# A change to a kernel

A Trainium2 kernel in raw Bass. Each change is traced through the code before it is run; then its result is given, and at the end why.

## The inputs

The reference program's inputs, by name, type and shape:

~~~text
x: float32 [8, 512, 256]
ctx_1024: float32 [8, 512, 256]
mask_1x1xSxS2_bk0: bool [1, 1, 512, 512]
L0_attn_Wq_down: float32 [256, 1024]
L0_attn_Wk_down: float32 [256, 1024]
L0_attn_Wv_down: float32 [256, 1024]
L0_attn_Wq_up_c: float32 [64, 8]
L0_attn_Wq_up_e: float32 [64, 8]
L0_attn_Wk_up_c: float32 [64, 8]
L0_attn_Wk_up_e: float32 [64, 8]
L0_attn_Wv_up: float32 [64, 16]
L0_attn_Wc: float32 [256, 256]
L0_xattn_w_q: float32 [256, 256]
L0_xattn_b_q: float32 [256]
L0_xattn_w_k: float32 [256, 256]
L0_xattn_b_k: float32 [256]
L0_xattn_w_v: float32 [256, 256]
L0_xattn_b_v: float32 [256]
L0_xattn_w_o: float32 [256, 256]
L0_xattn_b_o: float32 [256]
L0_ffn_router_w: float32 [256, 8]
L0_ffn_router_b: float32 [8]
L0_ffn_w1: float32 [8, 256, 1024]
L0_ffn_b1: float32 [8, 1024]
L0_ffn_w2: float32 [8, 1024, 256]
L0_ffn_b2: float32 [8, 256]
~~~

## The kernel

This version passes the check below. Parts that the changes do not touch are left out, as marked.

~~~python
import concourse.bass as bass
from concourse import mybir
from contextlib import ExitStack
F32 = mybir.dt.float32
F32R = mybir.dt.float32r
BF16 = mybir.dt.bfloat16
I32 = mybir.dt.int32
U8 = mybir.dt.uint8
ALU = mybir.AluOpType
ACT = mybir.ActivationFunctionType
AX = mybir.AxisListType
P = 128
B, S, C = 8, 512, 256
H, DH = 16, 16
LAT = 64
TT = S // P
KT = C // P
GROUPS, GH = 4, 4
PAIRS = H // 2
TURNS = 2 * B
NG = TURNS * GROUPS
SPAN = 16 * GROUPS
KEY_ROW = 3
SHIFT_ROW = 63
P1_ROWS = 63
ST_ROWS = 64
VW = DH + 1
VROW = H * VW + 16
BIG = float(2 ** 30)
EPS = 1e-5
E_N, DFF, CAP = 8, 1024, 512
NT = B * TT
NTOK = B * S
ROW = C + E_N
AHEAD = 13
ORDER = {"pv": 0, "st": 1, "p1": 2}
M_KINDS = ("xt", "qk", "v", "mt", "og", "ot", "y", "xt3", "lg")
def is_cross(t):
    return t >= B
def turned_by_vector(s):
    return s[0] == "qk" and s[1] == 0 and s[3] == 1
def pooled(s):
    return s[0] == "qk" and (not is_cross(s[1]) or s[2] == 0) and not turned_by_vector(s)
def high_first(s):
    return s[0] in ("xt", "ot") or (s[0] == "qk" and is_cross(s[1]) and s[2] == 1)
def program():
    at = {}
    def put(u, *step):
        at.setdefault(u, []).append(step)
# ... lines 50 to 66 left out
        far, near, own, after = (SPAN * (t + i) for i in (-2, -1, 0, 1))
# ... lines 68 to 92 left out
    base = SPAN * (B - 2)
# ... lines 94 to 103 left out
    place = {}
# ... lines 105 to 108 left out
STEPS = program()
M = ordinals(STEPS, lambda s: s[0] in M_KINDS)
HI = ordinals(STEPS, high_first)
PO = ordinals(STEPS, pooled)
def attention(nc, x_in, x1, x_out, table, dram, ident, identb, logits):
    ctx = ExitStack()
    with ctx:
        def sb(n, shape, dt):
            return ctx.enter_context(nc.sbuf_tensor(n, shape, dt))
        def sem(n):
            return ctx.enter_context(nc.semaphore(n))
# ... lines 120 to 158 left out
        up = sb("up", [P, 3, 32], F32)
        vary = sb("vary", [1, 1], I32)
        zero = sb("zero", [P, 1], F32)
# ... lines 162 to 166 left out
        ones = room[:, 7168:7232].bitcast(BF16)
# ... lines 168 to 173 left out
        ps_p1 = ctx.enter_context(nc.psum_tensor("ps_p1", [P, 3, S], F32))
        ps_st = ctx.enter_context(nc.psum_tensor("ps_st", [P, 2, S], F32))
        ps_o = ctx.enter_context(nc.psum_tensor("ps_o", [P, S], F32))
        ps_m = ctx.enter_context(nc.psum_tensor("ps_m", [P, 2, S], F32))
# ... lines 178 to 206 left out
        dve_chain = sem("dve_chain")
# ... lines 208 to 227 left out
        STACK_DMAS = 12
        MASK_LINKS = 8
        x_v = [a.rearrange("(b t p) c -> b p t c", b=B, p=P) for a in (x_in, x1, x_out, table)]
        key_dram = nc.dram_tensor("key_mask", [1, S], F32).ap()
        def width(g, kt):
            return 0 if is_cross(g // GROUPS) else kt * P
        def keys_of(g, qt):
            return S if is_cross(g // GROUPS) else (qt + 1) * P
        def p1_tile(n):
            return n % 2, n // 2 % TT, n // 8
        def m_bank(s):
            return ps_m[:, M[s] % 2, :]
        turned = [ps_st[:, 0, :], ps_st[:, 1, :], ps_o[:, :]]
        def head_order(w):
            return w.rearrange("p (r d j) -> p r d j", r=2, d=DH)
        def head_from(bank):
            return bank.rearrange("p (j r d) -> p r d j", r=2, d=DH)
# ... lines 245 to 361 left out
            def link(ins):
                chain[0] += 1
                ins.then_inc(pool_chain, 1)
                pool.wait_ge(pool_chain, chain[0])
# ... lines 366 to 703 left out
        def _(dve):
            chain = [0]
            def link(ins):
                chain[0] += 1
                ins.then_inc(dve_chain, 1)
                dve.wait_ge(dve_chain, chain[0])
            links = [0]
            def mask_link(ins, waits=True):
                links[0] += 1
                ins.then_inc(mask_chain, 1)
                if waits:
                    dve.wait_ge(mask_chain, links[0])
# ... lines 716 to 859 left out
            nc.vector.tensor_tensor(out=wo[:, 1, :, :], in0=wc_raw.rearrange("p (a c) -> p a c", a=KT),
                                    in1=wo[:, 0, :, :].bitcast(F32), op=ALU.subtract).then_inc(prep_lo, 1)
            dve.wait_ge(mask_mm, 1)
            nc.vector.tensor_scalar(out=some_key[:, :], in0=ps_st[:, 1, :], scalar1=1.0, scalar2=None, op0=ALU.min)
# ... lines 864 to 874 left out
            mask_link(nc.vector.tensor_copy(key_mask, ps_st[0:1, 1, :]), False)
            dve.wait_ge(small_loaded, 80)
            run(STEPS[third:])
def mixture(nc, out, table, logits, dram, ident):
    ctx = ExitStack()
    with ctx:
        def sb(n, shape, dt):
            return ctx.enter_context(nc.sbuf_tensor(f"moe_{n}", shape, dt))
        def sem(n):
            return ctx.enter_context(nc.semaphore(f"moe_{n}"))
        FT = DFF // P
        CT = CAP // P
        HI, LO = 32, 16
        BITS, UNROLL = 30, 6
        SC = E_N * NT
        top = sb("top", [P, NT], F32)
        tot = sb("tot", [P, NT], F32)
        score = sb("score", [P, E_N, NT], F32)
        bit = sb("bit", [P, 2, E_N], I32)
        thr = sb("thr", [P, E_N], I32)
        cand = sb("cand", [P, E_N], I32)
        won = sb("won", [P, E_N], I32)
        ge = sb("ge", [P, E_N, NT], BF16)
        cnt = sb("cnt", [P, E_N], BF16)
        above = sb("above", [P, E_N, NT], BF16)
        tied = sb("tied", [P, E_N, NT], BF16)
        need = sb("need", [P, E_N], F32)
        scan = sb("scan", [P, SC], F32)
        restart = sb("restart", [P, E_N, NT], F32)
        rank = sb("rank", [P, SC], F32)
        picked = sb("picked", [P, E_N, NT], BF16)
        place = sb("place", [P, E_N, NT], I32)
        place_hi = sb("place_hi", [P, E_N, NT], I32)
        place_lo = sb("place_lo", [P, E_N, NT], I32)
        ones = sb("ones", [P, P], BF16)
        before = sb("before", [P, P], BF16)
        iota = sb("iota", [P, HI], I32)
        tile_no = sb("tile_no", [P, NT], I32)
        part_no = sb("part_no", [P, 1], F32)
        part_i = sb("part_i", [P, 1], I32)
        hot_hi = sb("hot_hi", [P, 2, NT, HI], BF16)
        hot_lo = sb("hot_lo", [P, 2, NT, LO], BF16)
        hot_id = sb("hot_id", [P, 2, NT, 2, LO], BF16)
        id_part = sb("id_part", [HI, 2, LO], F32)
        id_tok = sb("id_tok", [HI, E_N, LO], I32)
        ids = sb("ids", [P, E_N, CT], I32)
        w1r = sb("w1r", [P, 2, KT, DFF], F32)
        w2r = sb("w2r", [P, 2, FT, C], F32)
# ... lines 923 to 934 left out
        ps_a = ctx.enter_context(nc.psum_tensor("moe_ps_a", [P, 2, S], F32))
        ps_h = ctx.enter_context(nc.psum_tensor("moe_ps_h", [P, 2, S], F32))
        ps_y = ctx.enter_context(nc.psum_tensor("moe_ps_y", [P, CT, S], F32))
# ... lines 938 to 940 left out
        dve_chain = sem("dve_chain")
        scores_stored = sem("scores_stored")
        scored = sem("scored")
        exp_in = sem("exp_in")
        exp_out = sem("exp_out")
        cnt_ready = sem("cnt_ready")
        cnt_sum = sem("cnt_sum")
        pre_in = sem("pre_in")
        pre_out = sem("pre_out")
        hot_ready = sem("hot_ready")
        id_sum = sem("id_sum")
        id_ready = sem("id_ready")
        ids_moved = sem("ids_moved")
        gathered = [sem(f"gathered_{q}") for q in range(2)]
        w_loaded = [sem(f"w_loaded_{q}") for q in range(2)]
        w_high = sem("w_high")
        w_low = sem("w_low")
# ... lines 958 to 971 left out
        def _(sp):
            sp.dma_start(b1[:, :, :], dram["b1"]).then_inc(in_loaded, 16)
            sp.dma_start(b2[:, :, :], dram["b2"].partition_broadcast(P)).then_inc(in_loaded, 16)
            def weights(e):
                q = e % 2
                if e >= 2:
                    sp.wait_ge(w_high, 4 * (e - 1))
                    sp.wait_ge(w_low, 4 * (e - 1))
                sp.dma_start(w1r[:, q, :, :], dram["w1"][e].rearrange("(k p) f -> p k f", p=P)).then_inc(w_loaded[q], 16)
                sp.dma_start(w2r[:, q, :, :], dram["w2"][e].rearrange("(k p) f -> p k f", p=P)).then_inc(w_loaded[q], 16)
            def listed(e):
                sp.wait_ge(id_ready, e + 1)
                sp.dma_start(ids[:, e, :], id_tok[:, e, :]).then_inc(ids_moved, 16)
                sp.wait_ge(ids_moved, 16 * (e + 1))
            weights(0)
            weights(1)
            sp.wait_ge(scored, 1)
            with nc.allow_non_contiguous_dma(reason="8 scores of a row"):
                sp.dma_start(table.rearrange("(t p) c -> p t c", p=P)[:, :, C:C + E_N], logits[:, :, :]).then_inc(scores_stored, 16)
            listed(0)
            listed(1)
            for e in range(2, E_N):
                weights(e)
                listed(e)
        @block.gpsimd
        def _(pool):
            n = 0
            for op in (
                lambda: nc.gpsimd.memset(ones[:, :], 1.0),
                lambda: nc.gpsimd.memset(before[:, :], 1.0),
                lambda: nc.gpsimd.affine_select(out=before[:, :], in_=before[:, :], compare_op=ALU.is_gt, fill=0.0,
                                                base=0, pattern=[[1, P]], channel_multiplier=-1),
                lambda: nc.gpsimd.iota(iota[:, :], pattern=[[1, HI]], base=0, channel_multiplier=0),
                lambda: nc.gpsimd.iota(tile_no[:, :], pattern=[[1, NT]], base=0, channel_multiplier=0),
                lambda: nc.gpsimd.iota(part_i[:, :], pattern=[[1, 1]], base=0, channel_multiplier=1),
                lambda: nc.gpsimd.tensor_copy(part_no[:, :], part_i[:, :]),
                lambda: nc.gpsimd.memset(restart[:, :, :], 1.0),
                lambda: nc.gpsimd.memset(restart[:, :, 0:1], 0.0),
            ):
                n += 1
                op().then_inc(pool_chain, 1)
                pool.wait_ge(pool_chain, n)
            pool.sem_inc(consts, 1)
            def gather(e):
                q = e % 2
                pool.wait_ge(ids_moved, 16 * (e + 1))
                if e >= 2:
                    pool.wait_ge(t_ready, KT * (e - 1))
                    pool.wait_ge(own_kept, e - 1)
                for c in range(CT):
                    nc.gpsimd.indirect_dma_start(out=tok[:, q, c, :], out_offset=None, in_=table[:, :],
                                                 in_offset=bass.IndirectOffsetOnAxis(ap=ids[:, e, c:c + 1], axis=0)
                                                 ).then_inc(gathered[q], 16)
            def scatter(e):
                if e > 0:
                    pool.wait_ge(scattered, 16 * CT * e)
                for c in range(CT):
                    pool.wait_ge(weighted, CT * e + (c + 1))
                    nc.gpsimd.indirect_dma_start(out=out[:, :], out_offset=bass.IndirectOffsetOnAxis(ap=ids[:, e, c:c + 1], axis=0),
                                                 in_=part[:, e % 2, c, :], in_offset=None, compute_op=ALU.add).then_inc(scattered, 16)
            pool.wait_ge(scores_stored, 16)
            gather(0)
            gather(1)
            for e in range(E_N):
                if e + 2 < E_N:
                    gather(e + 2)
                scatter(e)
            pool.wait_ge(scattered, 16 * CT * E_N)
        @block.tensor
        def _(pe):
            pe.wait_ge(consts, 1)
            def totals(k):
                pe.wait_ge(cnt_ready, k)
                nc.tensor.matmul(ps_h[:, 0, 0:E_N], ones[:, :], cnt[:, :], start=True, stop=True).then_inc(cnt_sum, 1)
            with pe.Fori(0, BITS // UNROLL) as i:
                for u in range(UNROLL):
                    totals(i * UNROLL + (u + 1))
            totals(BITS + 1)
            for k, flags in ((1, tied), (2, picked)):
                pe.wait_ge(pre_in, k)
                nc.tensor.matmul(ps_a[:, 0, 0:SC], before[:, :], flags[:, :, :].rearrange("p e t -> p (e t)"), start=True, stop=True)
                nc.tensor.matmul(ps_a[:, 1, 0:SC], ones[:, :], flags[:, :, :].rearrange("p e t -> p (e t)"),
                                 start=True, stop=True).then_inc(pre_out, 1)
            def list_ids(e):
                q = e % 2
                pe.wait_ge(hot_ready, e + 1)
                if e > 0:
                    pe.wait_ge(id_ready, e)
                if e >= 2:
                    pe.wait_ge(t_free, KT * (e - 1))
                for t in range(NT):
                    last = nc.tensor.matmul(ps_a[0:HI, 0, 0:2 * LO], hot_hi[:, q, t, :], hot_id[:, q, t, :, :].rearrange("p a b -> p (a b)"),
                                            start=(t == 0), stop=(t == NT - 1))
                last.then_inc(id_sum, 1)
            def turn_tokens(e, k):
                q = e % 2
                pe.wait_ge(gathered[q], 16 * CT * (e // 2 + 1))
                if k == 0:
                    pe.wait_ge(id_ready, min(e + 2, E_N))
                if e > 0:
                    pe.wait_ge(t_free, KT * (e - 1) + k + 1)
                for c in range(CT):
                    last = nc.tensor.transpose(ps_a[:, k, c * P:(c + 1) * P], tok[:, q, c, k * P:(k + 1) * P], ident[:, :])
                last.then_inc(t_ready, 1)
            def hidden(e, ft):
                q, i = e % 2, e * FT + ft
                if i >= 2:
                    pe.wait_ge(relu_done, i - 1)
                    pe.wait_ge(hid_high, i - 1)
                n = 0
                for k in range(KT):
                    for wp, xp in ((0, tok_h), (0, tok_l), (1, tok_h)):
                        last = nc.tensor.matmul(ps_h[:, i % 2, :], w1[:, q, wp, k, ft * P:(ft + 1) * P], xp[:, q, k, :],
                                                start=(n == 0), stop=(n == 3 * KT - 1))
                        n += 1
                last.then_inc(g_ready, 1)
            def result(e, ft):
                q, i = e % 2, e * FT + ft
                pe.wait_ge(hid_low, i + 1)
                if ft == 0 and e > 0:
                    pe.wait_ge(y_free, e)
                for c in range(CT):
                    at = slice(c * P, (c + 1) * P)
                    for n, (xp, wp) in enumerate(((hid_h, 0), (hid_h, 1), (hid_l, 0))):
                        last = nc.tensor.matmul(ps_y[:, c, 0:C], xp[:, i % 4, at], w2[:, q, wp, ft, :],
                                                start=(ft == 0 and n == 0), stop=(ft == FT - 1 and n == 2))
                last.then_inc(y_ready, 1)
            list_ids(0)
            list_ids(1)
            for k in range(KT):
                turn_tokens(0, k)
            for e in range(E_N):
                pe.wait_ge(w_low, 4 * (e + 1))
                pe.wait_ge(t_free, KT * (e + 1))
                for ft in range(FT):
                    hidden(e, ft)
                    if ft >= 2:
                        result(e, ft - 2)
                    if e + 2 < E_N and ft == 2:
                        list_ids(e + 2)
                    if e + 1 < E_N and ft >= FT - KT:
                        turn_tokens(e + 1, ft - (FT - KT))
                result(e, FT - 2)
                result(e, FT - 1)
        @block.scalar
        def _(act):
            act.wait_ge(exp_in, 1)
            nc.scalar.activation(logits[:, :, :], logits[:, :, :], ACT.Exp).then_inc(exp_out, 1)
            def high_w(e, part):
                q = e % 2
                if part == 0:
                    act.wait_ge(w_loaded[q], 32 * (e // 2 + 1))
                    if e >= 2:
                        act.wait_ge(y_ready, FT * (e - 1))
                if part < 2:
                    nc.scalar.activation(w1[:, q, 0, part, :], w1r[:, q, part, :], ACT.Copy).then_inc(w_high, 1)
                else:
                    at = slice((part - 2) * FT // 2, (part - 1) * FT // 2)
                    nc.scalar.activation(w2[:, q, 0, at, :], w2r[:, q, at, :], ACT.Copy).then_inc(w_high, 1)
            def high_tokens(e, k):
                act.wait_ge(t_ready, KT * e + (k + 1))
                nc.scalar.activation(tok_h[:, e % 2, k, :], ps_a[:, k, :], ACT.Copy).then_inc(t_high, 1)
            for part in range(4):
                high_w(0, part)
            act.wait_ge(in_loaded, 32)
            for k in range(KT):
                high_tokens(0, k)
            for e in range(E_N):
                for ft in range(FT):
                    i = e * FT + ft
                    act.wait_ge(g_ready, i + 1)
                    if i >= 2:
                        act.wait_ge(hid_low, i - 1)
                    nc.scalar.activation(relu[:, i % 2, :], ps_h[:, i % 2, :], ACT.Relu, bias=b1[:, e, ft:ft + 1]).then_inc(relu_done, 1)
                    if i >= 4:
                        act.wait_ge(y_ready, i - 3)
                    nc.scalar.activation(hid_h[:, i % 4, :], ps_h[:, i % 2, :], ACT.Relu, bias=b1[:, e, ft:ft + 1]).then_inc(hid_high, 1)
                    if e + 1 < E_N and 1 <= ft <= 4:
                        high_w(e + 1, ft - 1)
                    if e + 1 < E_N and ft >= FT - KT:
                        high_tokens(e + 1, ft - (FT - KT))
        @block.vector
        def _(dve):
            n = [0]
            def link(ins):
                n[0] += 1
                ins.then_inc(dve_chain, 1)
                dve.wait_ge(dve_chain, n[0])
            link(nc.vector.tensor_reduce(top[:, :], logits[:, :, :], AX.X, ALU.max))
            nc.vector.tensor_tensor(out=logits[:, :, :], in0=logits[:, :, :], in1=top[:, :].unsqueeze(2).to_broadcast([P, NT, E_N]),
                                    op=ALU.subtract).then_inc(exp_in, 1)
            dve.wait_ge(exp_out, 1)
            link(nc.vector.tensor_reduce(tot[:, :], logits[:, :, :], AX.X, ALU.add))
            link(nc.vector.reciprocal(tot[:, :], tot[:, :]))
            nc.vector.tensor_tensor(out=logits[:, :, :], in0=logits[:, :, :], in1=tot[:, :].unsqueeze(2).to_broadcast([P, NT, E_N]),
                                    op=ALU.mult).then_inc(scored, 1)
            dve.wait_ge(scored, 1)
            dve.wait_ge(consts, 1)
            nc.vector.memset(bit[:, 0, :], 1 << (BITS - 1))
            nc.vector.memset(cand[:, :], 1 << (BITS - 1))
            link(nc.vector.tensor_copy(score[:, :, :], logits[:, :, :].rearrange("p t e -> p e t")))
            STEPS = 5
            base = n[0]
            def bit_step(k, q, chain):
                done = 0
                def after(ins):
                    nonlocal done
                    done += 1
                    ins.then_inc(dve_chain, 1)
                    dve.wait_ge(dve_chain, chain + done)
                after(nc.vector.tensor_tensor(out=ge[:, :, :], in0=score[:, :, :],
                                              in1=cand[:, :].bitcast(F32).unsqueeze(2).to_broadcast([P, E_N, NT]), op=ALU.is_ge))
                with nc.allow_low_precision("counts up to 32 are exact"):
                    nc.vector.tensor_reduce(cnt[:, :], ge[:, :, :], AX.X, ALU.add).then_inc(cnt_ready, 1)
                nc.vector.tensor_scalar(out=bit[:, 1 - q, :], in0=bit[:, q, :], scalar1=1, scalar2=None,
                                        op0=ALU.logical_shift_right)
                nc.vector.tensor_tensor(out=thr[:, :], in0=cand[:, :], in1=bit[:, q, :], op=ALU.bitwise_xor).then_inc(dve_chain, 1)
                done += 1
                dve.wait_ge(dve_chain, chain + done)
                nc.vector.tensor_tensor(out=thr[:, :], in0=thr[:, :], in1=bit[:, 1 - q, :], op=ALU.bitwise_or).then_inc(dve_chain, 1)
                done += 1
                dve.wait_ge(cnt_sum, k)
                after(nc.vector.scalar_tensor_tensor(out=won[:, :], in0=ps_h[:, 0, 0:E_N], scalar=float(CAP), in1=bit[:, q, :],
                                                     op0=ALU.is_ge, op1=ALU.mult))
                after(nc.vector.tensor_tensor(out=cand[:, :], in0=thr[:, :], in1=won[:, :], op=ALU.bitwise_or))
                assert done == STEPS
            with dve.Fori(0, BITS // UNROLL) as i:
                for u in range(UNROLL):
                    bit_step(i * UNROLL + (u + 1), u % 2, i * (STEPS * UNROLL) + (base + STEPS * u))
            n[0] = base + BITS * STEPS
            def at_thr():
                return cand[:, :].bitcast(F32).unsqueeze(2).to_broadcast([P, E_N, NT])
            link(nc.vector.tensor_tensor(out=above[:, :, :], in0=score[:, :, :], in1=at_thr(), op=ALU.is_gt))
            nc.vector.tensor_tensor(out=tied[:, :, :], in0=score[:, :, :], in1=at_thr(), op=ALU.is_equal).then_inc(pre_in, 1)
            with nc.allow_low_precision("counts up to 32 are exact"):
                nc.vector.tensor_reduce(cnt[:, :], above[:, :, :], AX.X, ALU.add).then_inc(cnt_ready, 1)
            dve.wait_ge(cnt_sum, BITS + 1)
            link(nc.vector.tensor_scalar(out=need[:, :], in0=ps_h[:, 0, 0:E_N], scalar1=-1.0, scalar2=float(CAP), op0=ALU.mult, op1=ALU.add))
            def ranks(k):
                dve.wait_ge(pre_out, k)
                link(nc.vector.tensor_tensor_scan(out=scan[:, :], data0=restart[:, :, :].rearrange("p e t -> p (e t)"),
                                                  data1=ps_a[:, 1, 0:SC], initial=0.0, op0=ALU.mult, op1=ALU.add))
                link(nc.vector.tensor_tensor(out=scan[:, :], in0=scan[:, :], in1=ps_a[:, 1, 0:SC], op=ALU.subtract))
                link(nc.vector.tensor_tensor(out=rank[:, :], in0=scan[:, :], in1=ps_a[:, 0, 0:SC], op=ALU.add))
            rank_v = rank[:, :].rearrange("p (e t) -> p e t", e=E_N)
            ranks(1)
            link(nc.vector.tensor_tensor(out=rank_v, in0=rank_v, in1=need[:, :].unsqueeze(2).to_broadcast([P, E_N, NT]), op=ALU.is_lt))
            link(nc.vector.tensor_tensor(out=rank_v, in0=rank_v, in1=tied[:, :, :], op=ALU.mult))
            nc.vector.tensor_tensor(out=picked[:, :, :], in0=rank_v, in1=above[:, :, :], op=ALU.add).then_inc(pre_in, 1)
            dve.wait_ge(pre_in, 2)
            ranks(2)
            link(nc.vector.scalar_tensor_tensor(out=rank_v, in0=rank_v, scalar=1.0, in1=picked[:, :, :], op0=ALU.add, op1=ALU.mult))
            link(nc.vector.tensor_scalar(out=place[:, :, :], in0=rank_v, scalar1=-1.0, scalar2=None, op0=ALU.add))
            link(nc.vector.tensor_scalar(out=place_hi[:, :, :], in0=place[:, :, :], scalar1=4, scalar2=None, op0=ALU.arith_shift_right))
            link(nc.vector.tensor_scalar(out=place_lo[:, :, :], in0=place[:, :, :], scalar1=LO - 1, scalar2=None, op0=ALU.bitwise_and))
            def one_hots(e):
                q = e % 2
                if e >= 2:
                    dve.wait_ge(id_sum, e - 1)
                hi, lo = (v[:, e, :].unsqueeze(2) for v in (place_hi, place_lo))
                nc.vector.tensor_tensor(out=hot_hi[:, q, :, :], in0=hi.to_broadcast([P, NT, HI]),
                                        in1=iota[:, :].unsqueeze(1).to_broadcast([P, NT, HI]), op=ALU.is_equal)
                link(nc.vector.tensor_tensor(out=hot_lo[:, q, :, :], in0=lo.to_broadcast([P, NT, LO]),
                                             in1=iota[:, 0:LO].unsqueeze(1).to_broadcast([P, NT, LO]), op=ALU.is_equal))
                nc.vector.tensor_tensor(out=hot_id[:, q, :, 0, :], in0=hot_lo[:, q, :, :],
                                        in1=tile_no[:, :].unsqueeze(2).to_broadcast([P, NT, LO]), op=ALU.mult)
                nc.vector.tensor_scalar(out=hot_id[:, q, :, 1, :], in0=hot_lo[:, q, :, :], scalar1=part_no[:, 0:1], scalar2=None,
                                        op0=ALU.mult).then_inc(hot_ready, 1)
            def take_ids(e):
                q = e % 2
                dve.wait_ge(id_sum, e + 1)
                link(nc.vector.tensor_copy(id_part[:, q, :], ps_a[0:HI, 0, LO:2 * LO]))
                nc.vector.scalar_tensor_tensor(out=id_tok[:, e, :], in0=ps_a[0:HI, 0, 0:LO], scalar=float(P), in1=id_part[:, q, :],
                                               op0=ALU.mult, op1=ALU.add).then_inc(id_ready, 1)
            def low_w(e, part):
                q = e % 2
                dve.wait_ge(w_high, 4 * e + part + 1)
                if part < 2:
                    out_, raw, hi = w1[:, q, 1, part, :], w1r[:, q, part, :], w1[:, q, 0, part, :]
                else:
                    at = slice((part - 2) * FT // 2, (part - 1) * FT // 2)
                    out_, raw, hi = w2[:, q, 1, at, :], w2r[:, q, at, :], w2[:, q, 0, at, :]
                nc.vector.tensor_tensor(out=out_, in0=raw, in1=hi.bitcast(F32), op=ALU.subtract).then_inc(w_low, 1)
            def low_tokens(e, k):
                dve.wait_ge(t_high, KT * e + (k + 1))
                if k == 0:
                    nc.vector.tensor_copy(own[:, e % 2, :], tok[:, e % 2, :, C + e]).then_inc(own_kept, 1)
                nc.vector.tensor_tensor(out=tok_l[:, e % 2, k, :], in0=ps_a[:, k, :], in1=tok_h[:, e % 2, k, :].bitcast(F32),
                                        op=ALU.subtract).then_inc(t_free, 1)
            dve.wait_ge(in_loaded, 32)
            one_hots(0)
            take_ids(0)
            one_hots(1)
            take_ids(1)
            for part_ in range(4):
                low_w(0, part_)
            for k in range(KT):
                low_tokens(0, k)
            for e in range(E_N):
                for ft in range(FT):
                    i = e * FT + ft
                    dve.wait_ge(relu_done, i + 1)
                    dve.wait_ge(hid_high, i + 1)
                    nc.vector.tensor_tensor(out=hid_l[:, i % 4, :], in0=relu[:, i % 2, :], in1=hid_h[:, i % 4, :].bitcast(F32),
                                            op=ALU.subtract).then_inc(hid_low, 1)
                    if e == 0 and ft == 0:
                        one_hots(2)
                    if e + 3 < E_N and ft == 5:
                        one_hots(e + 3)
                    if e + 2 < E_N and ft == 3:
                        take_ids(e + 2)
                    if e + 1 < E_N and 1 <= ft <= 4:
                        low_w(e + 1, ft - 1)
                    if e + 1 < E_N and ft >= FT - KT:
                        low_tokens(e + 1, ft - (FT - KT))
# ... lines 1287 to 1294 left out
                for c in range(CT):
                    nc.vector.tensor_scalar(out=part[:, e % 2, c, :], in0=part[:, e % 2, c, :], scalar1=own[:, e % 2, c:c + 1],
                                            scalar2=None, op0=ALU.mult).then_inc(weighted, 1)
def layout(inputs):
    import numpy as np
    def arr(k):
        return np.asarray(inputs[k])
# ... lines 1302 to 1329 left out
def decoder_layer(nc, dram, out):
    with ExitStack() as ctx:
        ident = ctx.enter_context(nc.sbuf_tensor("ident", [P, P], F32))
        identb = ctx.enter_context(nc.sbuf_tensor("identb", [P, P], BF16))
        logits = ctx.enter_context(nc.sbuf_tensor("logits", [P, NT, E_N], F32))
        made = ctx.enter_context(nc.semaphore("ident_made"))
        with nc.Block() as block:
            @block.gpsimd
            def _(pool):
                nc.gpsimd.memset(ident[:, :], 0.0).then_inc(made, 1)
                nc.gpsimd.memset(identb[:, :], 0.0).then_inc(made, 1)
                pool.wait_ge(made, 2)
                for t in (ident, identb):
                    nc.gpsimd.affine_select(out=t[:, :], in_=t[:, :], compare_op=ALU.not_equal, fill=1.0, base=0,
                                            pattern=[[-1, P]], channel_multiplier=1).then_inc(made, 1)
                pool.wait_ge(made, 4)
        x1 = nc.dram_tensor("x_after_self", [NTOK, C], F32).ap()
        table = nc.dram_tensor("rows_with_scores", [NTOK, ROW], F32).ap()
        attention(nc, dram["x"], x1, out, table, dram, ident, identb, logits)
        mixture(nc, out, table, logits, dram, ident)
def kernel(**inputs):
    import numpy as np
    import concourse.bacc as bacc
    from concourse.bass_utils import run_bass_kernel_spmd
    nc = bacc.Bacc("TRN2", target_bir_lowering=False, num_devices=1)
    arrays, dram = {}, {}
    for name, a in layout(inputs).items():
        arrays[f"in_{name}_dram"] = a
        dram[name] = nc.dram_tensor(f"in_{name}_dram", a.shape, mybir.dt.from_np(a.dtype), kind="ExternalInput").ap()
    out = nc.dram_tensor("out_dram", [NTOK, C], F32, kind="ExternalOutput").ap()
    decoder_layer(nc, dram, out)
    got = run_bass_kernel_spmd(nc, [arrays], core_ids=[0])
    return np.asarray(got.results[0]["out_dram"]).reshape(B, S, C)
~~~

## The check

Each version is built for the chip and then run in the instruction-level simulator with its race detector on. The run must end, and the outputs must be finite and agree with the reference within bounds. A version can fail by a data race, a semaphore race, a deadlock, NaN or inf, wrong values, a read of memory that it has not written, or a refusal by the build. The simulator fills memory that was never written with NaN and refuses most reads of bytes that still belong to an earlier tile.

## Change 1, to the kernel above

~~~diff
--- before.py
+++ after.py
@@ -875,7 +875,7 @@
             mask_link(nc.vector.tensor_copy(key_mask, ps_st[0:1, 1, :]), False)
             dve.wait_ge(small_loaded, 80)
             run(STEPS[third:])
-def mixture(nc, out, table, logits, dram, ident):
+def mixture(nc, out, table, logits, dram, ident, identb):
     ctx = ExitStack()
     with ctx:
         def sb(n, shape, dt):
@@ -885,29 +885,34 @@
         FT = DFF // P
         CT = CAP // P
         HI, LO = 32, 16
-        BITS, UNROLL = 30, 6
-        SC = E_N * NT
+        BITS = 30
         top = sb("top", [P, NT], F32)
         tot = sb("tot", [P, NT], F32)
-        score = sb("score", [P, E_N, NT], F32)
-        bit = sb("bit", [P, 2, E_N], I32)
-        thr = sb("thr", [P, E_N], I32)
-        cand = sb("cand", [P, E_N], I32)
-        won = sb("won", [P, E_N], I32)
-        ge = sb("ge", [P, E_N, NT], BF16)
-        cnt = sb("cnt", [P, E_N], BF16)
-        above = sb("above", [P, E_N, NT], BF16)
-        tied = sb("tied", [P, E_N, NT], BF16)
-        need = sb("need", [P, E_N], F32)
-        scan = sb("scan", [P, SC], F32)
-        restart = sb("restart", [P, E_N, NT], F32)
-        rank = sb("rank", [P, SC], F32)
-        picked = sb("picked", [P, E_N, NT], BF16)
+        score = sb("score", [P, 2, P], F32)
+        ge = sb("ge", [P, 2, P], BF16)
+        thr = sb("thr", [P, 1], I32)
+        cand = sb("cand", [P, 1], I32)
+        won = sb("won", [P, 1], I32)
+        cnt = sb("cnt", [P, 1], BF16)
+        above = sb("above", [P, 2, P], F32)
+        tied = sb("tied", [P, 2, P], F32)
+        sums = sb("sums", [P, 2, 2], BF16)
+        begins = sb("begins", [P, 2, 2], F32)
+        need = sb("need", [P, 1], F32)
+        up_above = sb("up_above", [P, 2, P], F32)
+        up_tied = sb("up_tied", [P, 2, P], F32)
+        picked = sb("picked", [P, 2, P], F32)
+        rank = sb("rank", [P, 2, P], F32)
         place = sb("place", [P, E_N, NT], I32)
         place_hi = sb("place_hi", [P, E_N, NT], I32)
         place_lo = sb("place_lo", [P, E_N, NT], I32)
-        ones = sb("ones", [P, P], BF16)
+        one = sb("one", [P, P], F32)
         before = sb("before", [P, P], BF16)
+        own_row = sb("own_row", [P, E_N], BF16)
+        same = sb("same", [P, P], BF16)
+        same_before = sb("same_before", [P, P], BF16)
+        spread = sb("spread", [HI, P], F32)
+        quarter = sb("quarter", [P, 4], F32)
         iota = sb("iota", [P, HI], I32)
         tile_no = sb("tile_no", [P, NT], I32)
         part_no = sb("part_no", [P, 1], F32)
@@ -916,7 +921,8 @@
         hot_lo = sb("hot_lo", [P, 2, NT, LO], BF16)
         hot_id = sb("hot_id", [P, 2, NT, 2, LO], BF16)
         id_part = sb("id_part", [HI, 2, LO], F32)
-        id_tok = sb("id_tok", [HI, E_N, LO], I32)
+        id_tok = sb("id_tok", [HI, 2, LO], F32)
+        id_wide = sb("id_wide", [P, 2, LO], F32)
         ids = sb("ids", [P, E_N, CT], I32)
         w1r = sb("w1r", [P, 2, KT, DFF], F32)
         w2r = sb("w2r", [P, 2, FT, C], F32)
@@ -945,12 +951,17 @@
         exp_out = sem("exp_out")
         cnt_ready = sem("cnt_ready")
         cnt_sum = sem("cnt_sum")
-        pre_in = sem("pre_in")
-        pre_out = sem("pre_out")
+        score_turned = sem("score_turned")
+        sums_ready = sem("sums_ready")
+        begins_ready = sem("begins_ready")
+        rank_ready = sem("rank_ready")
+        place_turned = sem("place_turned")
         hot_ready = sem("hot_ready")
         id_sum = sem("id_sum")
         id_ready = sem("id_ready")
-        ids_moved = sem("ids_moved")
+        id_spread = sem("id_spread")
+        ids_ready = sem("ids_ready")
+        gathers_begun = sem("gathers_begun")
         gathered = [sem(f"gathered_{q}") for q in range(2)]
         w_loaded = [sem(f"w_loaded_{q}") for q in range(2)]
         w_high = sem("w_high")
@@ -979,25 +990,18 @@
                     sp.wait_ge(w_low, 4 * (e - 1))
                 sp.dma_start(w1r[:, q, :, :], dram["w1"][e].rearrange("(k p) f -> p k f", p=P)).then_inc(w_loaded[q], 16)
                 sp.dma_start(w2r[:, q, :, :], dram["w2"][e].rearrange("(k p) f -> p k f", p=P)).then_inc(w_loaded[q], 16)
-            def listed(e):
-                sp.wait_ge(id_ready, e + 1)
-                sp.dma_start(ids[:, e, :], id_tok[:, e, :]).then_inc(ids_moved, 16)
-                sp.wait_ge(ids_moved, 16 * (e + 1))
             weights(0)
             weights(1)
             sp.wait_ge(scored, 1)
             with nc.allow_non_contiguous_dma(reason="8 scores of a row"):
                 sp.dma_start(table.rearrange("(t p) c -> p t c", p=P)[:, :, C:C + E_N], logits[:, :, :]).then_inc(scores_stored, 16)
-            listed(0)
-            listed(1)
             for e in range(2, E_N):
                 weights(e)
-                listed(e)
         @block.gpsimd
         def _(pool):
             n = 0
             for op in (
-                lambda: nc.gpsimd.memset(ones[:, :], 1.0),
+                lambda: nc.gpsimd.memset(one[:, :], 1.0),
                 lambda: nc.gpsimd.memset(before[:, :], 1.0),
                 lambda: nc.gpsimd.affine_select(out=before[:, :], in_=before[:, :], compare_op=ALU.is_gt, fill=0.0,
                                                 base=0, pattern=[[1, P]], channel_multiplier=-1),
@@ -1005,8 +1009,9 @@
                 lambda: nc.gpsimd.iota(tile_no[:, :], pattern=[[1, NT]], base=0, channel_multiplier=0),
                 lambda: nc.gpsimd.iota(part_i[:, :], pattern=[[1, 1]], base=0, channel_multiplier=1),
                 lambda: nc.gpsimd.tensor_copy(part_no[:, :], part_i[:, :]),
-                lambda: nc.gpsimd.memset(restart[:, :, :], 1.0),
-                lambda: nc.gpsimd.memset(restart[:, :, 0:1], 0.0),
+                lambda: nc.gpsimd.memset(spread[:, :], 0.0),
+                lambda: nc.gpsimd.affine_select(out=spread[:, :].rearrange("h (k j) -> h k j", j=4), in_=spread[:, :].rearrange("h (k j) -> h k j", j=4),
+                                                compare_op=ALU.not_equal, fill=1.0, base=0, pattern=[[-1, HI], [0, 4]], channel_multiplier=1),
             ):
                 n += 1
                 op().then_inc(pool_chain, 1)
@@ -1014,7 +1019,7 @@
             pool.sem_inc(consts, 1)
             def gather(e):
                 q = e % 2
-                pool.wait_ge(ids_moved, 16 * (e + 1))
+                pool.wait_ge(ids_ready, e + 1)
                 if e >= 2:
                     pool.wait_ge(t_ready, KT * (e - 1))
                     pool.wait_ge(own_kept, e - 1)
@@ -1031,6 +1036,7 @@
                                                  in_=part[:, e % 2, c, :], in_offset=None, compute_op=ALU.add).then_inc(scattered, 16)
             pool.wait_ge(scores_stored, 16)
             gather(0)
+            pool.sem_inc(gathers_begun, 1)
             gather(1)
             for e in range(E_N):
                 if e + 2 < E_N:
@@ -1039,35 +1045,44 @@
             pool.wait_ge(scattered, 16 * CT * E_N)
         @block.tensor
         def _(pe):
+            pe.wait_ge(scored, 1)
+            for h in range(2):
+                last = nc.tensor.transpose(ps_a[:, 0, h * P:(h + 1) * P], logits[:, h * NT // 2:(h + 1) * NT // 2, :].rearrange("p t e -> p (t e)"), ident[:, :])
+            last.then_inc(score_turned, 1)
+            for k in range(BITS):
+                pe.wait_ge(cnt_ready, k + 1)
+                nc.tensor.matmul(ps_h[:, 0, 0:1], same[:, :], cnt[:, :], start=True, stop=True).then_inc(cnt_sum, 1)
+            pe.wait_ge(sums_ready, 1)
+            nc.tensor.matmul(ps_h[:, 1, 0:4], same_before[:, :], sums[:, :, :].rearrange("p k h -> p (k h)"), start=True, stop=False)
+            for k in range(2):
+                nc.tensor.matmul(ps_h[:, 1, 2 * k + 1:2 * k + 2], same[:, :], sums[:, k, 0:1], start=False, stop=(k == 1))
+            for h in range(2):
+                last = nc.tensor.matmul(ps_h[:, 0, 0:1], same[:, :], sums[:, 0, h:h + 1], start=(h == 0), stop=(h == 1))
+            last.then_inc(begins_ready, 1)
+            pe.wait_ge(rank_ready, 1)
+            for h in range(2):
+                last = nc.tensor.transpose(ps_a[:, 1, h * P:(h + 1) * P], rank[:, h, :], ident[:, :])
+            last.then_inc(place_turned, 1)
             pe.wait_ge(consts, 1)
-            def totals(k):
-                pe.wait_ge(cnt_ready, k)
-                nc.tensor.matmul(ps_h[:, 0, 0:E_N], ones[:, :], cnt[:, :], start=True, stop=True).then_inc(cnt_sum, 1)
-            with pe.Fori(0, BITS // UNROLL) as i:
-                for u in range(UNROLL):
-                    totals(i * UNROLL + (u + 1))
-            totals(BITS + 1)
-            for k, flags in ((1, tied), (2, picked)):
-                pe.wait_ge(pre_in, k)
-                nc.tensor.matmul(ps_a[:, 0, 0:SC], before[:, :], flags[:, :, :].rearrange("p e t -> p (e t)"), start=True, stop=True)
-                nc.tensor.matmul(ps_a[:, 1, 0:SC], ones[:, :], flags[:, :, :].rearrange("p e t -> p (e t)"),
-                                 start=True, stop=True).then_inc(pre_out, 1)
             def list_ids(e):
                 q = e % 2
                 pe.wait_ge(hot_ready, e + 1)
                 if e > 0:
-                    pe.wait_ge(id_ready, e)
+                    pe.wait_ge(ids_ready, e)
                 if e >= 2:
                     pe.wait_ge(t_free, KT * (e - 1))
                 for t in range(NT):
                     last = nc.tensor.matmul(ps_a[0:HI, 0, 0:2 * LO], hot_hi[:, q, t, :], hot_id[:, q, t, :, :].rearrange("p a b -> p (a b)"),
                                             start=(t == 0), stop=(t == NT - 1))
                 last.then_inc(id_sum, 1)
+            def spread_ids(e):
+                pe.wait_ge(id_ready, e + 1)
+                nc.tensor.matmul(ps_a[:, 0, 64:64 + LO], spread[:, :], id_tok[:, e % 2, :], start=True, stop=True).then_inc(id_spread, 1)
             def turn_tokens(e, k):
                 q = e % 2
                 pe.wait_ge(gathered[q], 16 * CT * (e // 2 + 1))
                 if k == 0:
-                    pe.wait_ge(id_ready, min(e + 2, E_N))
+                    pe.wait_ge(ids_ready, min(e + 2, E_N))
                 if e > 0:
                     pe.wait_ge(t_free, KT * (e - 1) + k + 1)
                 for c in range(CT):
@@ -1097,18 +1112,24 @@
                                                 start=(ft == 0 and n == 0), stop=(ft == FT - 1 and n == 2))
                 last.then_inc(y_ready, 1)
             list_ids(0)
+            spread_ids(0)
             list_ids(1)
+            spread_ids(1)
             for k in range(KT):
                 turn_tokens(0, k)
             for e in range(E_N):
-                pe.wait_ge(w_low, 4 * (e + 1))
+                pe.wait_ge(w_low, 4 * e + 2)
                 pe.wait_ge(t_free, KT * (e + 1))
                 for ft in range(FT):
                     hidden(e, ft)
+                    if ft == 2:
+                        pe.wait_ge(w_low, 4 * e + 4)
                     if ft >= 2:
                         result(e, ft - 2)
                     if e + 2 < E_N and ft == 2:
                         list_ids(e + 2)
+                    if e + 2 < E_N and ft == 4:
+                        spread_ids(e + 2)
                     if e + 1 < E_N and ft >= FT - KT:
                         turn_tokens(e + 1, ft - (FT - KT))
                 result(e, FT - 2)
@@ -1160,68 +1181,56 @@
             link(nc.vector.tensor_reduce(top[:, :], logits[:, :, :], AX.X, ALU.max))
             nc.vector.tensor_tensor(out=logits[:, :, :], in0=logits[:, :, :], in1=top[:, :].unsqueeze(2).to_broadcast([P, NT, E_N]),
                                     op=ALU.subtract).then_inc(exp_in, 1)
+            with nc.allow_low_precision("zeros and ones"):
+                link(nc.vector.tensor_reduce(own_row[:, :], identb[:, :].rearrange("p (t e) -> p e t", e=E_N), AX.X, ALU.max))
+            nc.vector.tensor_copy(same[:, :].rearrange("p (t e) -> p t e", e=E_N), own_row[:, :].unsqueeze(1).to_broadcast([P, P // E_N, E_N]))
             dve.wait_ge(exp_out, 1)
             link(nc.vector.tensor_reduce(tot[:, :], logits[:, :, :], AX.X, ALU.add))
             link(nc.vector.reciprocal(tot[:, :], tot[:, :]))
             nc.vector.tensor_tensor(out=logits[:, :, :], in0=logits[:, :, :], in1=tot[:, :].unsqueeze(2).to_broadcast([P, NT, E_N]),
                                     op=ALU.mult).then_inc(scored, 1)
-            dve.wait_ge(scored, 1)
+            nc.vector.memset(cand[:, :], 1 << (BITS - 1))
+            dve.wait_ge(score_turned, 1)
+            link(nc.vector.tensor_copy(score[:, :, :], ps_a[:, 0, 0:2 * P].rearrange("p (h k) -> p h k", h=2)))
+            for k in range(BITS):
+                bit = 1 << (BITS - 1 - k)
+                with nc.allow_low_precision("counts up to 256 are exact"):
+                    nc.vector.tensor_scalar(out=ge[:, :, :], in0=score[:, :, :], scalar1=cand[:, 0:1].bitcast(F32), scalar2=0.0,
+                                            op0=ALU.is_ge, op1=ALU.add, accum_out=cnt[:, :]).then_inc(cnt_ready, 1)
+                link(nc.vector.tensor_scalar(out=thr[:, :], in0=cand[:, :], scalar1=bit, scalar2=bit >> 1,
+                                             op0=ALU.bitwise_xor, op1=ALU.bitwise_or))
+                dve.wait_ge(cnt_sum, k + 1)
+                link(nc.vector.tensor_scalar(out=won[:, :], in0=ps_h[:, 0, 0:1], scalar1=float(CAP), scalar2=float(bit),
+                                             op0=ALU.is_ge, op1=ALU.mult))
+                link(nc.vector.tensor_tensor(out=cand[:, :], in0=thr[:, :], in1=won[:, :], op=ALU.bitwise_or))
+            limit = cand[:, 0:1].bitcast(F32)
+            with nc.allow_low_precision("counts up to 128 are exact"):
+                for i, (flags, op) in enumerate(((above, ALU.is_gt), (tied, ALU.is_equal))):
+                    for h in range(2):
+                        last = nc.vector.tensor_scalar(out=flags[:, h, :], in0=score[:, h, :], scalar1=limit, scalar2=0.0,
+                                                       op0=op, op1=ALU.add, accum_out=sums[:, i, h:h + 1])
             dve.wait_ge(consts, 1)
-            nc.vector.memset(bit[:, 0, :], 1 << (BITS - 1))
-            nc.vector.memset(cand[:, :], 1 << (BITS - 1))
-            link(nc.vector.tensor_copy(score[:, :, :], logits[:, :, :].rearrange("p t e -> p e t")))
-            STEPS = 5
-            base = n[0]
-            def bit_step(k, q, chain):
-                done = 0
-                def after(ins):
-                    nonlocal done
-                    done += 1
-                    ins.then_inc(dve_chain, 1)
-                    dve.wait_ge(dve_chain, chain + done)
-                after(nc.vector.tensor_tensor(out=ge[:, :, :], in0=score[:, :, :],
-                                              in1=cand[:, :].bitcast(F32).unsqueeze(2).to_broadcast([P, E_N, NT]), op=ALU.is_ge))
-                with nc.allow_low_precision("counts up to 32 are exact"):
-                    nc.vector.tensor_reduce(cnt[:, :], ge[:, :, :], AX.X, ALU.add).then_inc(cnt_ready, 1)
-                nc.vector.tensor_scalar(out=bit[:, 1 - q, :], in0=bit[:, q, :], scalar1=1, scalar2=None,
-                                        op0=ALU.logical_shift_right)
-                nc.vector.tensor_tensor(out=thr[:, :], in0=cand[:, :], in1=bit[:, q, :], op=ALU.bitwise_xor).then_inc(dve_chain, 1)
-                done += 1
-                dve.wait_ge(dve_chain, chain + done)
-                nc.vector.tensor_tensor(out=thr[:, :], in0=thr[:, :], in1=bit[:, 1 - q, :], op=ALU.bitwise_or).then_inc(dve_chain, 1)
-                done += 1
-                dve.wait_ge(cnt_sum, k)
-                after(nc.vector.scalar_tensor_tensor(out=won[:, :], in0=ps_h[:, 0, 0:E_N], scalar=float(CAP), in1=bit[:, q, :],
-                                                     op0=ALU.is_ge, op1=ALU.mult))
-                after(nc.vector.tensor_tensor(out=cand[:, :], in0=thr[:, :], in1=won[:, :], op=ALU.bitwise_or))
-                assert done == STEPS
-            with dve.Fori(0, BITS // UNROLL) as i:
-                for u in range(UNROLL):
-                    bit_step(i * UNROLL + (u + 1), u % 2, i * (STEPS * UNROLL) + (base + STEPS * u))
-            n[0] = base + BITS * STEPS
-            def at_thr():
-                return cand[:, :].bitcast(F32).unsqueeze(2).to_broadcast([P, E_N, NT])
-            link(nc.vector.tensor_tensor(out=above[:, :, :], in0=score[:, :, :], in1=at_thr(), op=ALU.is_gt))
-            nc.vector.tensor_tensor(out=tied[:, :, :], in0=score[:, :, :], in1=at_thr(), op=ALU.is_equal).then_inc(pre_in, 1)
-            with nc.allow_low_precision("counts up to 32 are exact"):
-                nc.vector.tensor_reduce(cnt[:, :], above[:, :, :], AX.X, ALU.add).then_inc(cnt_ready, 1)
-            dve.wait_ge(cnt_sum, BITS + 1)
-            link(nc.vector.tensor_scalar(out=need[:, :], in0=ps_h[:, 0, 0:E_N], scalar1=-1.0, scalar2=float(CAP), op0=ALU.mult, op1=ALU.add))
-            def ranks(k):
-                dve.wait_ge(pre_out, k)
-                link(nc.vector.tensor_tensor_scan(out=scan[:, :], data0=restart[:, :, :].rearrange("p e t -> p (e t)"),
-                                                  data1=ps_a[:, 1, 0:SC], initial=0.0, op0=ALU.mult, op1=ALU.add))
-                link(nc.vector.tensor_tensor(out=scan[:, :], in0=scan[:, :], in1=ps_a[:, 1, 0:SC], op=ALU.subtract))
-                link(nc.vector.tensor_tensor(out=rank[:, :], in0=scan[:, :], in1=ps_a[:, 0, 0:SC], op=ALU.add))
-            rank_v = rank[:, :].rearrange("p (e t) -> p e t", e=E_N)
-            ranks(1)
-            link(nc.vector.tensor_tensor(out=rank_v, in0=rank_v, in1=need[:, :].unsqueeze(2).to_broadcast([P, E_N, NT]), op=ALU.is_lt))
-            link(nc.vector.tensor_tensor(out=rank_v, in0=rank_v, in1=tied[:, :, :], op=ALU.mult))
-            nc.vector.tensor_tensor(out=picked[:, :, :], in0=rank_v, in1=above[:, :, :], op=ALU.add).then_inc(pre_in, 1)
-            dve.wait_ge(pre_in, 2)
-            ranks(2)
-            link(nc.vector.scalar_tensor_tensor(out=rank_v, in0=rank_v, scalar=1.0, in1=picked[:, :, :], op0=ALU.add, op1=ALU.mult))
-            link(nc.vector.tensor_scalar(out=place[:, :, :], in0=rank_v, scalar1=-1.0, scalar2=None, op0=ALU.add))
+            link(last)
+            link(nc.vector.tensor_tensor(out=same_before[:, :], in0=same[:, :], in1=before[:, :], op=ALU.mult))
+            dve.sem_inc(sums_ready, 1)
+            link(nc.vector.tensor_reduce(quarter[:, :], ident[:, :].rearrange("p (k j) -> p j k", j=4), AX.X, ALU.max))
+            dve.wait_ge(begins_ready, 1)
+            nc.vector.tensor_scalar(out=need[:, :], in0=ps_h[:, 0, 0:1], scalar1=-1.0, scalar2=float(CAP), op0=ALU.mult, op1=ALU.add)
+            link(nc.vector.tensor_copy(begins[:, :, :], ps_h[:, 1, 0:4].rearrange("p (k h) -> p k h", k=2)))
+            for i, (up, flags) in enumerate(((up_tied, tied), (up_above, above))):
+                for h in range(2):
+                    last = nc.vector.tensor_tensor_scan(out=up[:, h, :], data0=one[:, :], data1=flags[:, h, :],
+                                                        initial=begins[:, 1 - i, h:h + 1], op0=ALU.mult, op1=ALU.add)
+            link(last)
+            link(nc.vector.scalar_tensor_tensor(out=picked[:, :, :], in0=up_tied[:, :, :], scalar=need[:, 0:1], in1=tied[:, :, :],
+                                                op0=ALU.is_le, op1=ALU.mult))
+            nc.vector.scalar_tensor_tensor(out=rank[:, :, :], in0=up_tied[:, :, :], scalar=need[:, 0:1], in1=up_above[:, :, :],
+                                           op0=ALU.min, op1=ALU.add)
+            link(nc.vector.tensor_tensor(out=picked[:, :, :], in0=picked[:, :, :], in1=above[:, :, :], op=ALU.add))
+            nc.vector.tensor_tensor(out=rank[:, :, :], in0=rank[:, :, :], in1=picked[:, :, :], op=ALU.mult).then_inc(rank_ready, 1)
+            dve.wait_ge(place_turned, 1)
+            link(nc.vector.tensor_scalar(out=place[:, :, :], in0=ps_a[:, 1, 0:2 * P].rearrange("p (t e) -> p e t", e=E_N),
+                                         scalar1=-1.0, scalar2=None, op0=ALU.add))
             link(nc.vector.tensor_scalar(out=place_hi[:, :, :], in0=place[:, :, :], scalar1=4, scalar2=None, op0=ALU.arith_shift_right))
             link(nc.vector.tensor_scalar(out=place_lo[:, :, :], in0=place[:, :, :], scalar1=LO - 1, scalar2=None, op0=ALU.bitwise_and))
             def one_hots(e):
@@ -1241,8 +1250,17 @@
                 q = e % 2
                 dve.wait_ge(id_sum, e + 1)
                 link(nc.vector.tensor_copy(id_part[:, q, :], ps_a[0:HI, 0, LO:2 * LO]))
-                nc.vector.scalar_tensor_tensor(out=id_tok[:, e, :], in0=ps_a[0:HI, 0, 0:LO], scalar=float(P), in1=id_part[:, q, :],
+                nc.vector.scalar_tensor_tensor(out=id_tok[:, q, :], in0=ps_a[0:HI, 0, 0:LO], scalar=float(P), in1=id_part[:, q, :],
                                                op0=ALU.mult, op1=ALU.add).then_inc(id_ready, 1)
+            def column_ids(e):
+                q = e % 2
+                dve.wait_ge(id_spread, e + 1)
+                link(nc.vector.tensor_tensor(out=id_wide[:, q, :].rearrange("p (j c) -> p j c", j=4),
+                                             in0=ps_a[:, 0, 64:64 + LO].rearrange("p (j c) -> p j c", j=4),
+                                             in1=quarter[:, :].unsqueeze(2).to_broadcast([P, 4, 4]), op=ALU.mult))
+                with nc.allow_low_precision("one of four is not zero"):
+                    nc.vector.tensor_reduce(ids[:, e, :], id_wide[:, q, :].rearrange("p (j c) -> p c j", j=4), AX.X,
+                                            ALU.add).then_inc(ids_ready, 1)
             def low_w(e, part):
                 q = e % 2
                 dve.wait_ge(w_high, 4 * e + part + 1)
@@ -1261,12 +1279,17 @@
             dve.wait_ge(in_loaded, 32)
             one_hots(0)
             take_ids(0)
+            column_ids(0)
             one_hots(1)
             take_ids(1)
-            for part_ in range(4):
-                low_w(0, part_)
+            column_ids(1)
+            dve.wait_ge(gathers_begun, 1)
+            for half in range(2):
+                low_w(0, half)
             for k in range(KT):
                 low_tokens(0, k)
+            for half in range(2, 4):
+                low_w(0, half)
             for e in range(E_N):
                 for ft in range(FT):
                     i = e * FT + ft
@@ -1280,6 +1303,8 @@
                         one_hots(e + 3)
                     if e + 2 < E_N and ft == 3:
                         take_ids(e + 2)
+                    if e + 2 < E_N and ft == 4:
+                        column_ids(e + 2)
                     if e + 1 < E_N and 1 <= ft <= 4:
                         low_w(e + 1, ft - 1)
                     if e + 1 < E_N and ft >= FT - KT:
@@ -1346,7 +1371,7 @@
         x1 = nc.dram_tensor("x_after_self", [NTOK, C], F32).ap()
         table = nc.dram_tensor("rows_with_scores", [NTOK, ROW], F32).ap()
         attention(nc, dram["x"], x1, out, table, dram, ident, identb, logits)
-        mixture(nc, out, table, logits, dram, ident)
+        mixture(nc, out, table, logits, dram, ident, identb)
 def kernel(**inputs):
     import numpy as np
     import concourse.bacc as bacc
~~~

### Trace

1. The diff in order.
   - `mixture` takes `identb`; `BITS = 30` stays; `SC` and `UNROLL` go.
   - The selection buffers become `[P, 2, P]` or `[P, 1]`. New: `one`, `own_row`, `same`, `same_before`, `spread`, `quarter`, `sums`, `begins`, `up_*`, `id_wide`. `id_tok` becomes F32 `[HI, 2, LO]`.
   - Semaphores `pre_in`, `pre_out`, `ids_moved` go; `score_turned`, `sums_ready`, `begins_ready`, `rank_ready`, `place_turned`, `id_spread`, `ids_ready`, `gathers_begun` come.
   - SP loses `listed`. Pool fills `one` and `spread`, and gathers on `ids_ready`.
   - PE: transposes into `ps_a` banks 0 and 1, counts in `ps_h`, `spread_ids`, split `w_low` waits.
   - DVE: a new bit search, scans, `column_ids`, reordered `low_w`. The call passes `identb`.

2. Layout of scores. `logits[:, 16h:16h+16, :]` is 128 columns (t, e), so its transpose has row q = 8·t + e and column p. `score[:, h, p]` is token (16h + t)·128 + p of expert q % 8. PE waits `scored` 1, DVE waits `score_turned` 1 before reading bank 0. `ident` was made in a previous block that ends with `pool.wait_ge(made, 4)`.

3. Who writes `same` before the first count? `own_row[p, e]` is the max over t of `identb[p, 8t+e]`, 1 where p % 8 = e, and it is linked. The copy into `same` carries no increment, but `cnt_ready` is raised by a later DVE instruction. The Trainium skill describes the VectorE queue as strict FIFO, and linked DVE completions lie between. So PE reads finished bytes.

4. Bit search by hand.
   - k = 0: `cand` = 2^29 (memset, then the linked score copy). `ge` accumulates into `cnt`, at most 256, exact in bf16. `thr` = 2^29 xor 2^29 or 2^28. PE sums rows with equal q % 8; DVE waits `cnt_sum` 1; `won` = 0 or 2^29; `cand` = `thr` or `won`.
   - k = 14: bit = 2^15; `cnt_ready` reaches 15 and `cnt_sum` 15.
   - k = 29: bit = 1, `bit >> 1` = 0, so no trailing bit is left set.
   `cnt` is rewritten only after `cnt_sum` of the previous trip. `ps_h` bank 0 is rewritten only after the next `cnt_ready`, which follows the linked `won` read. Both bitwise operations act on I32, and the float powers of two are exact.

5. Are `last` and its delayed link sound? `dve.wait_ge(consts, 1)` sits between creating `last` and `link(last)`. The increment is attached to that fourth instruction and the following wait sees it; FIFO covers the other three. `before` is covered by `consts`. `same_before` is linked, then `dve.sem_inc(sums_ready, 1)` runs after the wait, so PE sees finished `sums` and `same_before`.

6. Does the partial accumulation in `ps_h[:, 1, 0:4]` hold? The first matmul clears the bank's bits and writes columns 0..3, setting their bits. The two `start=False` matmuls add to columns 1 and 3, the half-1 columns, the half-0 totals. The following `start=True` goes to bank 0, whose bits are separate. The Trainium skill's PSUM page says `last_mm` has no observable effect on hardware. `begins[k, h]` is thus rows before q in its half, plus half 0 for h = 1.

7. Ranks. `before` keeps f − p > 0, so as stationary it sums earlier rows. The scan multiplies by `one`, adds flags and starts at `begins[:, 1, h]` for tied and `begins[:, 0, h]` for above: inclusive counts in token order. A tied token is picked if its count is at most `need`. Rank is the above count plus min(tied count, `need`), so picked tokens get 1..512 and others 0; minus 1 gives places 0..511 or −1. `need` and `begins` are finished at the link. `rank`'s first write is followed by a linked instruction before its in-place product. PE waits `rank_ready`, and `"p (t e) -> p e t"` on 256 columns restores 32 tiles.

8. Does `spread` match the old DMA? HI = 32, and 128 / 4 = 32 columns groups, so `[32, 32, 4]` fits and `spread[h, 4h+j]` = 1. The matmul gives row p the list of `id_tok[p // 4]`. `quarter[p, j]` is 1 where p % 4 = j, so the reduction gives `id_tok[p // 4, 4(p % 4) + c]`. The flat copy of `[32, 16]` to `[128, 4]` is the same mapping. Ids are at most 4095 in F32, converted to I32.

9. Bank 0 of `ps_a` under reuse. Could `spread_ids` meet a DVE read? It waits `id_ready`, raised after both reads of `take_ids`. `list_ids(1)` waits `ids_ready` 1, after the column read. `turn_tokens(0, 0)` waits `ids_ready` 2. Middle trip e = 3: `list_ids(5)` at ft 2 waits `ids_ready` 5 and `t_free` 8; `spread_ids(5)` at ft 4 waits `id_ready` 6; `turn_tokens(4, 0)` at ft 6 waits `ids_ready` 6. Last: for e = 5, `ids_ready` reaches 8, and `turn_tokens(7, 0)` at e = 6 asks for 8. All banks are guarded.

10. Slot reuse: `id_tok` slot 0 is rewritten by `take_ids(2)`, and DVE passed `id_spread` 1 in `column_ids(0)`. `ids` has one column block per expert, so `scatter` reads stable entries. `id_wide` is DVE only, with links between uses.

11. Is there a cycle in the main loop? PE at ft 4 issues `hidden(4)`, `result(2)`, then waits for DVE's `take_ids` at ft 3, which needs `hidden(3)` and the `id_sum` of ft 2. DVE at ft 4 needs `hidden(4)`, issued before the spread, then waits `id_spread`. Before the loop, `gathers_begun` needs `scores_stored` and `ids_ready` 1, both reached before that wait. No cycle.

12. Weights. `hidden(e, 0..2)` reads `w1` alone, whose parts 0 and 1 make `w_low` 4e + 2. `result(e, 0)` comes after the wait for 4e + 4. For e = 0, DVE's remaining halves follow `low_tokens`, which needs PE's turns and ACT's `t_high`; ACT has issued all four `high_w` by then. Last: 4·7 + 4 = 32, eight experts of four parts. SP's raw-buffer waits still count all four.

13. Removed blocks: the `restart` memsets, SP's `ids_moved` waits and DVE's `scored` wait leave with their readers in the printed lines. Lines 923 to 934, 938 to 940, 958 to 971 and 1287 to 1294 are left out. Buffers grow by about 2.4 KiB a partition; the total cannot be formed.

14. Operand legality: Pool touches SBUF only; `column_ids`, `place` and `won` have one PSUM tensor input. Pointer scalars `limit`, `need` and `begins` are F32 `[P, 1]`. Narrow outputs of sums sit under `allow_low_precision`.

15. Nothing found leads to a failure. The riskiest new access is `spread_ids` writing bank 0 between list and token use; `pe.wait_ge(id_ready, e + 1)` and the `ids_ready` waits close it. Remaining doubt is a check on the accumulator form or the partial group. The forecast is a pass.

Verdict before the run: it passes the check (chance of passing: 84 in 100).

### Result

The version passed the check. It also gave the right result on a Trainium2 chip.

## Why change 1 passed

A near version failed with a semaphore race:

~~~text
SemaphoreRace: DVE (I-26007) waits for semaphore $173 moe_gathered_0 >= 32, which can be met by Pool (I-23201) (incremented it to 16), Pool (I-23204) (incremented it to 32) and also by Pool (I-23207) (incremented it to 48), Pool (I-23210) (incremented it to 64): on hardware the wait may pass after either.
~~~

From that version to this one:

~~~diff
--- before.py
+++ after.py
@@ -962,4 +962,5 @@
         id_spread = sem("id_spread")
         ids_ready = sem("ids_ready")
+        gathers_begun = sem("gathers_begun")
         gathered = [sem(f"gathered_{q}") for q in range(2)]
         w_loaded = [sem(f"w_loaded_{q}") for q in range(2)]
@@ -1036,4 +1037,5 @@
             pool.wait_ge(scores_stored, 16)
             gather(0)
+            pool.sem_inc(gathers_begun, 1)
             gather(1)
             for e in range(E_N):
@@ -1282,5 +1284,5 @@
             take_ids(1)
             column_ids(1)
-            dve.wait_ge(gathered[0], 32)
+            dve.wait_ge(gathers_begun, 1)
             for half in range(2):
                 low_w(0, half)
~~~

The easiest place to break was the new wait before DVE's first `low_w`. The near version had `dve.wait_ge(gathered[0], 32)` there. `gather(0)` issues CT = 4 indirect DMAs that each raise `gathered[0]` by 16, and nothing waits between them. The message names that wait and shows the increments to 16, 32, 48 and 64: different DMAs can meet 32, so the value does not say which have landed. The Trainium skill's DMA page gives the same rule: in-flight DMAs sharing a semaphore fill each other's counts.

This version waits on `gathers_begun`, which one printed line raises once: `pool.sem_inc(gathers_begun, 1)`, after `gather(0)` is issued. Only one increment can meet `dve.wait_ge(gathers_begun, 1)`.

That increment does not say the tokens landed, and it need not. `low_w` is guarded by `w_high`. `low_tokens` is guarded by `t_high`, which follows `t_ready`, and PE raises `t_ready` after `pe.wait_ge(gathered[q], 16 * CT * (e // 2 + 1))`, 64 for the first gather, the full total. The wait looks like a pacing device; likely it keeps DVE work behind the start of the gather. The near version on a chip: not run.

The trace in hindsight. The forecast was right, but the deciding risk was barely examined. Step 11 asked only whether `gathers_begun` could deadlock; no step asked which increments can meet it, or what guards the gathered rows.

Step 11 is false in "both reached before that wait": `scores_stored` comes from an SP DMA that nothing orders before DVE's arrival. The true reason is that it needs nothing from DVE beyond `scored`.

Recounted, step 13's growth is 2426 bytes, as stated. The pass settles the doubts of step 15, the accumulator form and the partial group, and the space total left open in step 13.

To carry over. When a wait is added on a semaphore that several in-flight DMAs raise, check that it asks for their full total, or that every increment it does not count is ordered after the wait or after the increments it counts; to learn only that issue has begun, check that a separate increment meets the wait under the same rule and that other waits guard the data.
